# A change to a kernel

A Trainium2 kernel in raw Bass. Each change is traced through the code before it is run; then its result is given, and at the end why.

## The inputs

The reference program's inputs, by name, type and shape:

~~~text
x: float32 [16, 128, 256]
ctx_2048: float32 [16, 128, 256]
mask_BxS2_bf1: bool [16, 128]
mask_Bx1xSxS2_ff0: float32 [16, 1, 128, 128]
mask_BxS2_ik0: int32 [16, 128]
L0_xattn_ln1_w: float32 [256]
L0_xattn_ln1_b: float32 [256]
L0_xattn_q_w: float32 [256, 256]
L0_xattn_q_b: float32 [256]
L0_xattn_k_w: float32 [256, 256]
L0_xattn_k_b: float32 [256]
L0_xattn_v_w: float32 [256, 256]
L0_xattn_v_b: float32 [256]
L0_xattn_cproj_w: float32 [256, 256]
L0_xattn_cproj_b: float32 [256]
L0_xattn_ln2_w: float32 [256]
L0_xattn_ln2_b: float32 [256]
L0_xattn_fc_w: float32 [256, 1024]
L0_xattn_fc_b: float32 [1024]
L0_xattn_proj_w: float32 [1024, 256]
L0_xattn_proj_b: float32 [256]
L1_xattn_Wq: float32 [256, 256]
L1_xattn_bq: float32 [256]
L1_xattn_Wk: float32 [256, 64]
L1_xattn_bk: float32 [64]
L1_xattn_Wv: float32 [256, 64]
L1_xattn_bv: float32 [64]
L1_xattn_Wo: float32 [256, 256]
L1_xattn_bo: float32 [256]
L1_xattn_gamma: float32 [256]
L1_xattn_beta: float32 [256]
L2_xattn_q_w: float32 [256, 256]
L2_xattn_q_b: float32 [256]
L2_xattn_kv_w: float32 [256, 512]
L2_xattn_kv_b: float32 [512]
L2_xattn_out_w: float32 [256, 256]
L2_xattn_out_b: float32 [256]
L2_xattn_postnorm_w: float32 [256]
L2_xattn_mlp_w1: float32 [256, 1024]
L2_xattn_mlp_b1: float32 [1024]
L2_xattn_mlp_w2: float32 [1024, 256]
L2_xattn_mlp_b2: float32 [256]
L3_xattn_Wq: float32 [256, 256]
L3_xattn_Wk: float32 [256, 256]
L3_xattn_Wv: float32 [256, 256]
L3_xattn_Wo: float32 [256, 256]
L3_xattn_ln_gamma: float32 [256]
L3_xattn_ln_beta: float32 [256]
L3_xattn_gate: float32 [1]
~~~

## The kernel

This version passes the check below. Parts that the changes do not touch are left out, as marked.

~~~python
from contextlib import ExitStack
import numpy as np
import concourse.bass as bass
from concourse import mybir
B = 16
T = 128
D = 256
DT = D // 128
INNER = 4 * D
FT = INNER // 128
G = 2
GT = G * T
# ... lines 13 to 19 left out
class Layer:
    def __init__(self, name, heads, head, kv_heads, key_tiles, unit, scale, eps, ln_x=False, ln_c=False,
# ... lines 22 to 32 left out
        for key, tiles, width in [("q", DT, D), ("k", DT, self.kc), ("v", DT, self.kc), ("o", DT, D)] + (
                [("f", DT, INNER), ("m", FT, D)] if mlp else []):
            self.place[key] = (first, tiles, width)
            first += tiles * width
# ... lines 37 to 49 left out
VECTORS = {
# ... lines 51 to 60 left out
def chunks_of(layer):
    found = []
    shapes = dict(q=(D, D), k=(D, layer.kc), v=(D, layer.kc), kv=(D, 2 * layer.kc), o=(D, D), f=(D, INNER),
                  m=(INNER, D))
    for key in MATRICES[layer.name]:
        tall, broad = shapes[key]
        for tile in range(tall // 128):
            for c0 in range(0, broad, 512):
                found.append((layer.name, key, tile, c0, min(512, broad - c0)))
    return found
# ... lines 71 to 77 left out
def side_work(i):
# ... lines 79 to 81 left out
    if real(x) and (layer_of(x).ln_x or layer_of(x).ln_c):
        work.append((("SX", x), 0.0))
    if real(w):
        work += [(("V", w, k), 1.45 if layer_of(w).kc == D else 1.3) for k in range(layer_of(w).key_tiles)]
    if real(x) and (layer_of(x).ln_x or layer_of(x).ln_c):
        work.append((("NX", x), 0.0))
    if real(x):
        work.append((("TX", x), 0.5))
    if real(m) and layer_of(m).mlp:
        work += [(("F", m, c), 1.45) for c in range(FT // 2)]
    if real(x) and not layer_of(x).load_ct:
        work.append((("TC", x), 0.5))
    if real(x):
        work.append((("Q", x), 1.45))
# ... lines 96 to 98 left out
    if real(w) and layer_of(w).float_mask:
        work.append((("MK", w), 0.0))
    if real(a):
        if layer_of(a).name != "L3":
            work.append((("RB", a), 0.0))
        work.append((("TO", a), 0.5))
    if real(m) and layer_of(m).mlp:
        work.append((("M", m, 0), 2.9))
    if real(a):
        work.append((("O", a), 1.45))
    if real(m) and layer_of(m).mlp:
        work.append((("M", m, 1), 2.9))
    if real(a) and layer_of(a).name != "L3":
        work.append((("NP", a), 0.0))
        if layer_of(a).mlp:
            work += [(("MB", a), 0.0), (("TL", a), 0.5)]
    return work
def spread(i):
    places = 2 * len(layer_of(i).units)
    found = [[] for _ in range(places)]
    work = side_work(i)
    total, done, at, low, placed = sum(c for _, c in work), 0.0, 0, {}, {}
    for key, cost in work:
        want = int(done / total * places) if total else 0
        low = {"F": 0, "V": 1, "TO": 4, "O": placed.get("TO", 0) + 2, "Q": placed.get("TX", 0) + 2,
               "K": placed.get("TC", 0) + 2, "TL": placed.get("O", 0) + 2,
               "M": placed.get("F", 0) + 2}.get(key[0], 0)
        if key[0] == "F" and key[2] > 0:
# ... lines 127 to 133 stand in the diff
    def __init__(self, sem, step=1):
        self.sem, self.step, self.count, self.risen = sem, step, {}, set()
    def plan(self, keys):
        for key in keys:
            assert key not in self.count, key
            self.count[key] = len(self.count) + 1
    def rise(self, key):
        assert key in self.count and key not in self.risen, key
        self.risen.add(key)
        return self.sem, self.step
    def at(self, key):
        return self.step * self.count[key]
def xattn_program(nc, ins, out):
    F32, F32R, BF16 = mybir.dt.float32, mybir.dt.float32r, mybir.dt.bfloat16
    ALU, ACT, AX = mybir.AluOpType, mybir.ActivationFunctionType, mybir.AxisListType
    ctx = ExitStack()
    with ctx:
        def sb(name, shape, dt=F32):
            return ctx.enter_context(nc.sbuf_tensor(name, shape, dt))
# ... lines 153 to 155 left out
        def signal(name, step=1):
            signals.append(Signal(ctx.enter_context(nc.semaphore(name)), step))
# ... lines 158 to 185 left out
        o_t = sb("o_t", [128, 2, 256])
        m_neg = sb("m_neg", [128, 2, 8])
        m_parts = sb("m_parts", [128, 2, 128], BF16)
        m_rows = sb("m_rows", [128, 2, 128], BF16)
# ... lines 190 to 198 left out
        ident_b = sb("ident_b", [128, 128], BF16)
# ... lines 200 to 214 left out
        ps_d = [ctx.enter_context(nc.psum_tensor(f"ps_d{i}", [128, 512], F32)) for i in range(2)]
# ... lines 216 to 224 left out
        N = len(units)
        first_unit = [units.index((i,) + layer_of(i).units[0]) for i in range(ITERS)]
        last_unit = [first_unit[i] + len(layer_of(i).units) - 1 for i in range(ITERS)]
        before = {i: [key for key, _ in side_work(i)] for i in (-2, -1)}
        beside = {}
        for i in range(ITERS):
            for p, keys in enumerate(spread(i)):
                beside[first_unit[i] + p // 2, p % 2] = keys
        behind = [key for key, _ in side_work(ITERS)]
        side = before[-2] + before[-1] + [key for n in range(N) for h in range(2) for key in beside[n, h]] + behind
        def in_psum(key):
            return key[0] in ("F", "V", "TX", "TC", "Q", "K", "TO", "M", "O", "TL") or key[0:2] == ("W", "L3")
        uses = [key for key in side if in_psum(key) and not (key[0] == "M" and key[2] == 1)]
        use_of = {key: n for n, key in enumerate(uses)}
        projected = [key for key in side if key[0] in ("Q", "K")]
        temps = [key for key in side if key[0] in ("TX", "TC", "TO", "TL", "F", "Q", "K")]
# ... lines 241 to 252 stand in the diff
        late_keys = [key for key in chunk_keys if key[1] != "L0"]
        def low_by_dve(key):
            return key[1] == "L3" or key[2] == "q" or key[1] == "L0" and key[2] in ("k", "v", "o")
        def low_made(key):
            g = s_out[use_of[key] % 2] if key[1] == "L3" else w_lo_dve if low_by_dve(key) else w_lo
            return g.sem, g.at(key)
        def last_low(layer, matrices):
            return low_made([key for key in of_layer[layer.name] if key[2] in matrices][-1])
        def last_key_load(i):
            layer = layer_of(i)
            return (i, layer.key_tiles - 1, len(K_SLOTS) - 1) if layer.float_mask else (i, "bias")
        def home_of_m(key):
            return ("M", key[1], 0) if key[0] == "M" else key
        def bank(key):
            return ps_s[use_of[home_of_m(key)] % 2]
        def temp(key):
            return t32[temp_of[key] % 4]
        def temp_free(key):
# ... lines 271 to 278 stand in the diff
        const_ready.plan(["eye_b", "select", "mask_f", "count", "bias0", "bias1", "inverse", "ok", "factors"])
        cleared = signal("cleared")
        cleared.plan(["no_max", "v0", "v1", "k0", "k1", "one0", "one1"])
        tanh_ready = signal("tanh_ready")
        tanh_ready.plan(["gate"])
        const_loaded = signal("const_loaded", 16)
        const_loaded.plan(["u8", "i32", "gate"])
        bias_stored = signal("bias_stored", 16)
        bias_stored.plan(["bias", "ok"])
        factor_loaded = signal("factor_loaded", 16)
        factor_loaded.plan(["ok"])
        cols_loaded = {layer.name: signal(f"cols_loaded_{layer.name}", 16) for layer in LAYERS}
        vectors_ready = signal("vectors_ready")
        vectors_ready.plan(["L0", "L1", "L2"])
        v_bias_stored = signal("v_bias_stored", 16)
        v_bias_stored.plan(["v"])
        first_loaded = {key: signal(f"first_loaded_{n}", 16) for n, key in enumerate(of_layer["L0"])}
# ... lines 296 to 314 left out
        z_less = [signal(f"z_less{f}") for f in range(2)]
# ... lines 316 to 329 left out
        mt_full, mt_out = signal("mt_full"), signal("mt_out")
        pv_full, pv_out = signal("pv_full"), signal("pv_out")
        ot_full, ot_out = signal("ot_full"), signal("ot_out")
        step_sem = ctx.enter_context(nc.semaphore("vector_step"))
# ... lines 334 to 345 left out
        for key in of_layer["L0"]:
            first_loaded[key].plan(["chunk"])
        for n, key in enumerate(late_keys):
# ... lines 349 to 358 left out
        for g in z_less:
            g.plan([n for n in range(N) if is_masked(n)])
# ... lines 361 to 380 left out
        for g in (m_ready, mt_full, mt_out):
            g.plan([n for n in range(N) if not is_masked(n)])
        for g in (pv_full, pv_out, ot_full, ot_out):
            g.plan(range(N))
        def weight(key, layer):
            start, tiles, width = layer.place[key]
            of = w_big if layer.mlp else w_small
            return [t[:, start:start + tiles * width].rearrange("p (k n) -> p k n", k=tiles) for t in of]
# ... lines 389 to 416 left out
        def staged(key):
            width = key[5]
            if key[1] != "L0":
                return raw[late_keys.index(key) % 2][:, 0:width]
# ... lines 421 to 429 left out
            return probs[:].rearrange("p a b -> p (a b)")[:, 256 * n:256 * n + width]
        def homes(key, part):
            _, name, matrix, tile, c0, width = key
# ... lines 433 to 441 left out
            return [(of, to[:, c0:c0 + width])]
        def turned_homes(key, part):
            _, name, matrix, tile, c0, width = key
            layer = LAYERS[int(name[1])]
            d, found = bank(key), []
            for into in range(DT):
                of = d[:, 128 * into:128 * into + 128]
                if matrix in ("q", "k"):
                    n = 128 // layer.head
                    to = by_dimension(weight(matrix, layer)[part][:, into, :], layer.heads)
                    found.append((by_head(of, layer), to[:, n * tile:n * (tile + 1), :]))
                else:
                    found.append((of, weight(matrix, layer)[part][:, into, 128 * tile:128 * tile + 128]))
            return found
        def column_loads(layer):
            c, v, name, found = cols[layer.name], VECTORS[layer.name], layer.prefix, []
            for key, col in (("w1", W1_COL), ("b1", B1_COL)):
                if key in v:
                    of = ins[name + v[key]].rearrange("(c p) -> p c", p=128)
                    found.append((c[:, col:col + of.shape[1]], of))
            if "q" in v:
                of = ins[name + v["q"]].rearrange("(h d) -> d h", d=layer.head)
                per = 128 // layer.heads
                for t in range(DT):
                    found.append((c[:, Q_COL + t:Q_COL + t + 1], of[per * t:per * t + per, :].unsqueeze(2)))
                if "kv" in v:
                    of = ins[name + v["kv"]].rearrange("(h d e) -> e d h", d=layer.head, e=2)[0]
                    found.append((rows[layer.name, "v"][:], v_bias_dram.partition_broadcast(128)))
                else:
                    of = ins[name + v["k"]].rearrange("(h d) -> d h", d=layer.head)
                    found.append((rows[layer.name, "v"][:], ins[name + v["v"]].partition_broadcast(128)))
                per = layer.k_rows // layer.kv_heads
                for t in range(layer.k_tiles):
                    found.append((c[0:layer.k_rows, K_COL + t:K_COL + t + 1],
                                  of[per * t:per * t + per, :].unsqueeze(2)))
            for key in ("o", "m", "gamma", "beta"):
                if key in v:
                    found.append((rows[layer.name, key][:], ins[name + v[key]].partition_broadcast(128)))
            for key, col in (("w2", W2_COL), ("b2", B2_COL), ("f", F_COL)):
                if key in v:
                    of = ins[name + v[key]].rearrange("(c p) -> p c", p=128)
                    found.append((c[:, col:col + of.shape[1]], of))
            return found
# ... lines 485 to 488 left out
        with nc.Block() as block:
            @block.sync
            def _(sp):
                def load_first(key):
                    _, name, matrix, tile, c0, width = key
                    sp.dma_start(staged(key), ins[LAYERS[0].prefix + MATRICES[name][matrix]][
                        128 * tile:128 * tile + 128, c0:c0 + width]).then_inc(*first_loaded[key].rise("chunk"))
                def load_chunk(key):
                    _, name, matrix, tile, c0, width = key
                    n = late_keys.index(key)
                    sp.wait_ge(*low_made(late_keys[n - 2] if n >= 2 else of_layer["L0"][15 + 2 * n]))
                    sp.dma_start(staged(key), ins[name + "_xattn_" + MATRICES[name][matrix]][
                        128 * tile:128 * tile + 128, c0:c0 + width]).then_inc(*raw_loaded[n % 2].rise(key))
# ... lines 502 to 517 left out
                def stack_queries(i):
# ... lines 519 to 523 left out
                    for n, (p0, slot, count) in enumerate(Q_SLOTS):
# ... lines 525 to 527 left out
                def stack_keys(i):
                    layer, s, g = layer_of(i), i % 2, i % GROUPS
                    part = layer.head * layer.kv_heads * GT
                    for k in range(layer.key_tiles):
                        sp.wait_ge(k_written[s][k].sem, k_written[s][k].at(i))
                        for n, (p0, slot, count) in enumerate(K_SLOTS):
# ... lines 534 to 544 left out
                def store_ct(i):
                    if layer_of(i).store_ct:
                        sp.wait_ge(lo_ready.sem, lo_ready.at(("TC", i)))
                        for n, (x, t) in enumerate((("hi", c_hi), ("lo", c_lo))):
# ... lines 549 to 607 left out
            def _(pe):
                def split_product(to, lhs, rhs, start=True, stop=True):
                    n = len(lhs)
                    for i, (a, b) in enumerate(zip(lhs, rhs)):
                        for j, (x, w) in enumerate(((a[0], b[0]), (a[0], b[1]), (a[1], b[0]))):
# ... lines 613 to 636 left out
                def projection(key, matrix, source, width):
                    d = take(key)
                    hi, lo = weight(matrix, layer_of(key[1]))
                    for b in range(G):
                        cut = slice(b * T, b * T + T)
                        last = split_product(d[:, b * width:(b + 1) * width],
# ... lines 643 to 654 left out
                def side_step(key):
# ... lines 656 to 692 left out
                    elif kind == "TO":
                        pe.wait_ge(ot_out.sem, ot_out.at(last_unit[i]))
# ... lines 695 to 713 left out
                            last = split_product(d[:, j * GT:(j + 1) * GT],
                                                 [(hi[:, kt, cut], lo[:, kt, cut]) for kt in range(DT)],
                                                 [(p_hi[:, kt, :], p_lo[:, kt, :]) for kt in range(DT)])
                        last.then_inc(*s_full.rise(key))
                    elif kind == "M":
                        b = key[2]
                        if b == 0:
                            pe.wait_ge(lo_ready.sem, lo_ready.at(("F", i, FT // 2 - 1)))
                            take(key)
                        d = bank(key)
                        hi, lo = weight("m", layer_of(i))
                        cut = slice(b * T, b * T + T)
                        last = split_product(d[:, b * D:(b + 1) * D],
                                             [(hid_hi[:, j, cut], hid_lo[:, j, cut]) for j in range(FT)],
# ... lines 728 to 740 stand in the diff
                    U, KT = layer.unit, layer.key_tiles
                    if n == first_unit[i] and f == 0:
                        pe.wait_ge(q_stacked[s].sem, q_stacked[s].at((i, 2)))
                        pe.wait_ge(k_stacked[s].sem, k_stacked[s].at(last_key_load(i)))
                        if i - GROUPS in masked and i < 2 * GROUPS + 2:
                            pe.wait_ge(bias_cleared.sem, bias_cleared.at(s))
                        if i < 2:
                            pe.wait_ge(cleared.sem, cleared.at("one1"))
                    if n >= 1:
                        pe.wait_ge(a_out.sem, a_out.at((n - 1, f)))
                    for j in range(U // 2):
                        h = h0 + f * (U // 2) + j
                        last = nc.tensor.matmul(
                            ps_a[f][:, j * KT * T:(j + 1) * KT * T], q_stack(i)[0:ROWS, h, cut],
                            k_stack(i)[0:ROWS, :, h // layer.group, cut] if KT == 2 else
                            k_stack(i)[0:ROWS, 0, h // layer.group, cut])
# ... lines 757 to 764 stand in the diff
                    layer, cut = layer_of(i), slice(b * T, b * T + T)
                    pe.wait_ge(mt_out.sem, mt_out.at(n))
                    for f in range(2):
                        if n >= 1:
                            pe.wait_ge(b_out.sem, b_out.at((n - 1, f)))
                        d = ps_b[f]
                        for j in range(4):
                            u, k = (j, f) if layer.key_tiles == 2 else (4 * f + j, 0)
                            to = d[:, j * T:(j + 1) * T]
                            nc.tensor.matmul(to, k_stack(i)[0:ROWS, k, (h0 + u) // layer.group, cut],
                                             q_stack(i)[0:ROWS, h0 + u, cut], start=True, stop=False)
                            last = nc.tensor.matmul(to, select[:, u, :], m_rows[:, n % 2, :], start=False, stop=True)
                        last.then_inc(*b_full.rise((n, f)))
                def turn_scores(n):
                    for f in range(2):
                        if n >= 1:
                            pe.wait_ge(b_out.sem, b_out.at((n - 1, f)))
                        pe.wait_ge(z_less[f].sem, z_less[f].at(n))
                        for j in range(4):
                            last = nc.tensor.transpose(ps_b[f][:, j * T:(j + 1) * T],
                                                       z_half(n, f)[:, j * T:(j + 1) * T], ident[:])
                        last.then_inc(*b_full.rise((n, f)))
                def weighted_values(n):
                    i, b, h0 = units[n]
                    layer, KT = layer_of(i), layer_of(i).key_tiles
                    if n == first_unit[i]:
                        for k in range(KT):
                            key = ("V", i, k)
# ... lines 793 to 799 stand in the diff
                            e = probs[:, (2 * n + half) % 4, j * T:(j + 1) * T]
                            last = nc.tensor.matmul(
                                d[32 * (u % 4):32 * (u % 4) + 32, (u // 4) * T:(u // 4) * T + T],
                                stationary_values(i, b * KT + k, (h0 + u) // layer.group), e, start=k == 0,
                                stop=k == KT - 1)
# ... lines 805 to 811 stand in the diff
                pe.wait_ge(eye_ready.sem, eye_ready.at("eye"))
                for key in before[-2] + before[-1]:
                    side_step(key)
# ... lines 815 to 835 stand in the diff
                        for key in beside[n, 1]:
                            side_step(key)
                for key in behind:
                    side_step(key)
            @block.scalar
            def _(act):
                def full(key):
                    act.wait_ge(s_full.sem, s_full.at(key))
                    return bank(key)
                def left(key):
                    return s_out[use_of[key] % 2].rise(key)
                def evacuate(key, layer, w_col=None, b_col=None):
                    to = temp(key)
                    if temp_of[key] >= 4:
                        act.wait_ge(*temp_free(key))
                    d = full(key)
                    if w_col is None:
                        nc.scalar.activation(flat(to[:]), d[:], ACT.Copy).then_inc(*left(key))
# ... lines 854 to 861 left out
                def side_step(key):
                    kind, i = key[0], key[1]
                    if kind == "W":
                        layer = LAYERS[int(key[1][1])]
                        scale = layer.scale if key[2] == "q" else 1.0
                        if key[1] == "L3":
                            full(key)
                            for of, to in turned_homes(key, 0):
                                last = nc.scalar.activation(to, of, ACT.Copy, scale=scale)
# ... lines 871 to 877 left out
                        for of, to in homes(key, 0):
                            last = nc.scalar.activation(to, of, ACT.Copy, scale=scale)
# ... lines 880 to 943 left out
                def load_ct(i):
                    if layer_of(i).load_ct:
# ... lines 946 to 948 left out
                        for n, (x, t) in enumerate((("hi", c_hi), ("lo", c_lo))):
# ... lines 950 to 955 left out
                        act.dma_start(mask_tok[i % 2][:], ins["mask_Bx1xSxS2_ff0"].rearrange("b o q k -> b (o q) k")[
                            g * G:g * G + G, :, :].rearrange("b q k -> q b k")).then_inc(
                            *mask_loaded[i % 2].rise(i))
                def load_residual(i):
                    if i >= 2:
                        act.wait_ge(y_stored[i % 2].sem, y_stored[i % 2].at(i - 2))
                    if i < 2:
                        act.wait_ge(*low_made(of_layer["L0"][11 if i == 0 else -1]))
                    if i >= GROUPS:
                        act.wait_ge(y_stored[i % 2].sem, y_stored[i % 2].at(i - GROUPS))
                    act.dma_start(x_tok[i % 2][:], tokens(x_dram[i // GROUPS], i)).then_inc(
                        *residual_loaded[i % 2].rise(i))
                def load_columns(layer):
                    g = cols_loaded[layer.name]
# ... lines 970 to 975 stand in the diff
                        z = z_half(n, 1)[:, j * T:(j + 1) * T]
                        last = nc.scalar.activation(z, z, ACT.Identity, scale=-1.0, bias=m_neg[:, n % 2, 4 + j:5 + j])
                    last.then_inc(*z_less[1].rise(n))
                load_columns(LAYERS[0])
                act.wait_ge(const_loaded.sem, const_loaded.at("gate"))
                nc.scalar.activation(gate[:, 1:2], gate[:, 0:1], ACT.Tanh).then_inc(*tanh_ready.rise("gate"))
                act.wait_ge(eye_ready.sem, eye_ready.at("half"))
                nc.scalar.activation(act_spare[:, 1:2], minus_half[:, 0:1], ACT.Exp)
                for key in before[-2] + before[-1]:
                    side_step(key)
                for key in of_layer["L0"][8:14]:
                    _, name, matrix, tile, c0, width = key
                    act.dma_start(staged(key), ins[LAYERS[0].prefix + MATRICES[name][matrix]][
                        128 * tile:128 * tile + 128, c0:c0 + width]).then_inc(*first_loaded[key].rise("chunk"))
                with nc.allow_non_contiguous_dma(reason="a few hundred elements, once"):
                    act.dma_start(v_bias_dram.unsqueeze(1), ins["L2_xattn_kv_b"].rearrange(
                        "(n e) -> n e", e=2)[:, 1:2]).then_inc(*v_bias_stored.rise("v"))
# ... lines 993 to 1010 stand in the diff
                                                 scale=-1.0 if is_masked(n) and f else 1.0).then_inc(
                                *b_out.rise((n, f)))
                        if n == first_unit[units[n][0]]:
                            if real(units[n][0] - 1):
                                load_residual(units[n][0] - 1)
                            if real(units[n][0] + 1):
                                load_mask(units[n][0] + 1)
# ... lines 1018 to 1030 stand in the diff
            @block.vector
            def _(dve):
                def full(key):
                    dve.wait_ge(s_full.sem, s_full.at(key))
                    return bank(key)
                def left(key):
                    return s_out[use_of[home_of_m(key)] % 2].rise(home_of_m(key))
                def tick():
                    steps["n"] += 1
                    return step_sem, 1
                def here():
                    dve.wait_ge(step_sem, steps["n"])
                def norm_stats(f, i, source, eps, square):
                    for b in range(G):
# ... lines 1045 to 1073 left out
                def side_step(key):
                    kind, i = key[0], key[1]
                    if kind == "W" and key[1] == "L3":
                        scale = LAYERS[3].scale if key[2] == "q" else 1.0
                        dve.wait_ge(w_hi.sem, w_hi.at(key))
                        for n, ((of, lo), (_, hi)) in enumerate(zip(turned_homes(key, 1), turned_homes(key, 0))):
# ... lines 1080 to 1157 left out
                    elif kind == "MK":
# ... lines 1159 to 1197 left out
                def maxima(n):
                    i, b, h0 = units[n]
                    layer = layer_of(i)
                    U, p = layer.unit, n % 2
                    if layer.float_mask:
                        if n == first_unit[i]:
                            dve.wait_ge(mask_clamped.sem, mask_clamped.at(i))
                        if is_masked(n - 2):
                            dve.wait_ge(b_full.sem, b_full.at((n - 2, 1)))
                        for f in range(2):
                            dve.wait_ge(a_full.sem, a_full.at((n, f)))
                            nc.vector.tensor_copy(spare[:, f:f + 1], minus_half[:, 0:1])
                            for j in range(4):
                                u = 4 * f + j
                                last = nc.vector.tensor_tensor_reduce(
                                    out=z_half(n, f)[:, j * T:(j + 1) * T], in0=ps_a[f][:, j * T:(j + 1) * T],
                                    in1=mask_tok[i % 2][:, b, :], scale=1.0, scalar=-LARGEST, op0=ALU.add,
                                    op1=ALU.max, accum_out=m_neg[:, p, u:u + 1])
                                if j < 3:
                                    last.then_inc(*tick())
# ... lines 1218 to 1223 stand in the diff
                            in_=ps_a[f][:].rearrange("p (h k) -> p h k", h=U // 2), axis=AX.X, op=ALU.max,
                            negate=True).then_inc(*a_out.rise((n, f)))
                    dve.wait_ge(a_out.sem, a_out.at((n, 1)))
                    nc.vector.tensor_copy(m_parts[:, p, 0:U], m_neg[:, p, 0:U]).then_inc(*tick())
                    here()
                    nc.vector.tensor_tensor(out=m_parts[:, p, 8:8 + U], in0=m_neg[:, p, 0:U], in1=m_parts[:, p, 0:U],
                                            op=ALU.subtract).then_inc(*m_ready.rise(n))
                def divide(n):
                    i, b, h0 = units[n]
                    layer = layer_of(i)
                    U, HD = layer.unit, layer.head
                    if n == first_unit[i] and i >= 2:
# ... lines 1236 to 1243 stand in the diff
                        out=by_head(heads_out[i % 2][:, b, h0 * HD:(h0 + U) * HD], layer), in0=d[:, :, 0:HD],
                        in1=r_inv[:, n % 2, 0:U].unsqueeze(2).broadcast_to([128, U, HD]), op=ALU.mult).then_inc(
                        *ot_out.rise(n))
                def clear_and_mask():
                    for s in range(2):
                        nc.vector.memset(values[s][:], 0.0).then_inc(*cleared.rise(f"v{s}"))
                    nc.vector.memset(m_parts[:], 0.0).then_inc(*cleared.rise("no_max"))
                    for s in range(2):
                        nc.vector.memset(f32(stacks[s][:, 32 * GT:48 * GT]), 0.0).then_inc(*cleared.rise(f"k{s}"))
                    for s in range(2):
                        nc.vector.memset(stacks[s][PR:PR + 1, 0:16 * GT], 1.0).then_inc(*cleared.rise(f"one{s}"))
                    dve.wait_ge(eye_ready.sem, eye_ready.at("eye"))
                    nc.vector.tensor_copy(ident_b[:], ident[:]).then_inc(*const_ready.rise("eye_b"))
                    nc.vector.tensor_tensor(
# ... lines 1258 to 1277 left out
                    nc.vector.tensor_scalar(q, q, layer.scale, None, ALU.mult).then_inc(
                        *vectors_ready.rise(layer.name))
                def later_vectors():
                    scale_query_bias(LAYERS[1])
                    dve.wait_ge(factor_loaded.sem, factor_loaded.at("ok"))
                    dve.wait_ge(tanh_ready.sem, tanh_ready.at("gate"))
                    nc.vector.tensor_scalar(gate[:, 2:2 + B], gate[:, 2:2 + B], gate[:, 1:2], None,
                                            ALU.mult).then_inc(*const_ready.rise("factors"))
                for key in before[-2][0:-2]:
                    side_step(key)
                scale_query_bias(LAYERS[0])
                for key in before[-2][-2:]:
                    side_step(key)
                clear_and_mask()
# ... lines 1292 to 1297 stand in the diff
                    for s in range(2):
                        if n == first_unit[2 * GROUPS - 1 + s] + 1:
                            dve.wait_ge(b_full.sem, b_full.at((n - 2, 1)))
                            nc.vector.memset(stacks[s][PR:PR + 1, 40 * GT:48 * GT], 0.0).then_inc(
# ... lines 1302 to 1314 stand in the diff
            def _(pool):
                def power(f, i):
                    pool.wait_ge(spread_ready[f].sem, spread_ready[f].at(i))
                    nc.gpsimd.tensor_tensor(out=rstd[f][:], in0=variance[f][:], in1=minus_half[:],
                                            op=ALU.pow).then_inc(*rstd_ready[f].rise(i))
                def low_half(key, hi, lo):
                    pool.wait_ge(hi_ready.sem, hi_ready.at(key))
                    nc.gpsimd.tensor_tensor(out=lo, in0=temp(key)[:], in1=f32(hi), op=ALU.subtract).then_inc(
                        *lo_ready.rise(key))
                def side_step(key):
                    kind, i = key[0], key[1]
                    if kind == "W" and not low_by_dve(key):
                        pool.wait_ge(w_hi.sem, w_hi.at(key))
                        pairs = list(zip(homes(key, 1), homes(key, 0)))
# ... lines 1329 to 1376 left out
                        nc.gpsimd.tensor_tensor(out=x_tok[s][:], in0=x_tok[s][:],
                                                in1=repeat(rows[layer_of(i).name, "m"][:], G), op=ALU.add).then_inc(
                            *mlp_bias_added.rise(i))
                def scores_less_maxima(n):
                    pool.wait_ge(a_out.sem, a_out.at((n, 0)))
                    z = z_half(n, 0).rearrange("p (h k) -> p h k", h=4)
                    nc.gpsimd.tensor_tensor(out=z, in0=z, in1=m_neg[:, n % 2, 0:4].unsqueeze(2).broadcast_to(
                        [128, 4, T]), op=ALU.subtract).then_inc(*z_less[0].rise(n))
                nc.gpsimd.memset(ident[:], 0.0).then_inc(*eye_ready.rise("zero"))
                nc.gpsimd.memset(minus_half[:], -0.5).then_inc(*eye_ready.rise("half"))
                pool.wait_ge(eye_ready.sem, eye_ready.at("half"))
                nc.gpsimd.affine_select(out=ident[:], in_=ident[:], compare_op=ALU.not_equal, fill=1.0, base=0,
                                        pattern=[[-1, 128]], channel_multiplier=1).then_inc(*eye_ready.rise("eye"))
                for key in before[-2] + before[-1]:
# ... lines 1391 to 1398 stand in the diff
                    side_step(key)
def kernel(**inputs):
    import numpy as _np
    import concourse.bacc as _bacc
    from concourse import mybir as _mybir
    from concourse.bass_utils import run_bass_kernel_spmd as _run
    nc = _bacc.Bacc("TRN2", target_bir_lowering=False, num_devices=1)
    arrays, ins = {}, {}
    for name, a in inputs.items():
        a = _np.ascontiguousarray(a)
        if a.dtype == _np.bool_:
            a = a.view(_np.uint8)
        arrays[f"in_{name}_dram"] = a
        ins[name] = nc.dram_tensor(f"in_{name}_dram", a.shape, _mybir.dt.from_np(a.dtype), kind="ExternalInput").ap()
# ... lines 1413 to 1416 left out
~~~

## The check

Each version is built for the chip and then run in the instruction-level simulator with its race detector on. The run must end, and the outputs must be finite and agree with the reference within bounds. A version can fail by a data race, a semaphore race, a deadlock, NaN or inf, wrong values, a read of memory that it has not written, or a refusal by the build. The simulator fills memory that was never written with NaN and refuses most reads of bytes that still belong to an earlier tile. The race detector takes semaphore waits and drains, with what follows from them, as order. Queue order serves between TensorE's matmuls and transposes, except in the row-tile case below; on another engine it does not order a compute instruction's write after an earlier compute instruction's read, whatever the distance. It also counts as data races, when nothing orders them, two engines on one PSUM bank and 32-partition quadrant, reads included; two matmuls from different row tiles of one tiling mode into one bank and quadrant; and two Pool instructions in which different Q7 cores both read or both write the same 16 partitions, the cores being counted from each operand's start partition. A wait on an engine's compute instruction covers its earlier compute instructions. Most reads of SBUF or PSUM bytes last written under another tensor's name are refused, padding included.

## Change 1, to the kernel above

~~~diff
--- before.py
+++ after.py
@@ -127,7 +127,7 @@
             want = placed["F"]
         at = min(max(at, want, low), places - 1)
         placed[key[0]] = at
-        found[at].append(key)
+        found[min(at, places - 4) if key[0] == "MK" else at].append(key)
         done += cost
     return found
 class Signal:
@@ -241,12 +241,6 @@
         temp_of = {key: n for n, key in enumerate(temps)}
         def is_masked(n):
             return 0 <= n < N and layer_of(units[n][0]).float_mask
-        att_uses = []
-        for n in range(N + 2):
-            att_uses += [("MT", n)] if n < N and not is_masked(n) else []
-            att_uses += [("OT", n - 2)] if n >= 2 else []
-            att_uses += [("PV", n - 1)] if 1 <= n <= N else []
-        att_use_of = {key: n for n, key in enumerate(att_uses)}
         halves = [(n, f) for n in range(N) for f in range(2)]
         chunk_keys = [key for key in side if key[0] == "W"]
         of_layer = {layer.name: [("W",) + c for c in CHUNKS[layer.name]] for layer in LAYERS}
@@ -271,8 +265,8 @@
             was = temps[temp_of[key] - 4]
             g = parts_ready if was[0] in ("Q", "K") else lo_ready
             return g.sem, g.at(was)
-        def att_bank(key):
-            return ps_d[att_use_of[key] % 2]
+        outputs_place, maxima_place = ps_d[0][:, 0:256], ps_d[0][:, 256:320].bitcast(BF16)
+        values_place = ps_d[1][:, 0:256]
         eye_ready = signal("eye_ready")
         eye_ready.plan(["zero", "half", "eye"])
         const_ready = signal("const_ready")
@@ -728,13 +722,6 @@
                                              [(hi[:, j, :], lo[:, j, :]) for j in range(FT)])
                         if b == 1:
                             last.then_inc(*s_full.rise(key))
-                def att_take(key):
-                    n = att_use_of[key]
-                    if n >= 2:
-                        kind, u = att_uses[n - 2]
-                        g = {"MT": mt_out, "PV": pv_out, "OT": ot_out}[kind]
-                        pe.wait_ge(g.sem, g.at(u))
-                    return att_bank(key)
                 def scores_for_maxima(n, f):
                     i, b, h0 = units[n]
                     layer, s, cut = layer_of(i), i % 2, slice(b * T, b * T + T)
@@ -757,8 +744,11 @@
                     last.then_inc(*a_full.rise((n, f)))
                 def turn_maxima(n):
                     pe.wait_ge(m_ready.sem, m_ready.at(n))
-                    d = att_take(("MT", n))
-                    nc.tensor.transpose(d[:, 0:64].bitcast(BF16), m_parts[:, n % 2, :], ident_b[:]).then_inc(
+                    if n >= 1 and not is_masked(n - 1):
+                        pe.wait_ge(mt_out.sem, mt_out.at(n - 1))
+                    if n >= 4:
+                        pe.wait_ge(ot_out.sem, ot_out.at(n - 4))
+                    nc.tensor.transpose(maxima_place, m_parts[:, n % 2, :], ident_b[:]).then_inc(
                         *mt_full.rise(n))
                 def scores_less_maxima(n):
                     i, b, h0 = units[n]
@@ -793,7 +783,9 @@
                             g = s_out[use_of[key] % 2]
                             pe.wait_ge(g.sem, g.at(key))
                     pe.wait_ge(b_out.sem, b_out.at((n, 1)))
-                    d = att_take(("PV", n))
+                    if n >= 1:
+                        pe.wait_ge(pv_out.sem, pv_out.at(n - 1))
+                    d = values_place
                     for k in range(KT):
                         for u in range(layer.unit):
                             half, j = (k, u) if KT == 2 else (u // 4, u % 4)
@@ -805,7 +797,11 @@
                     last.then_inc(*pv_full.rise(n))
                 def turn_outputs(n):
                     pe.wait_ge(pv_out.sem, pv_out.at(n))
-                    d = att_take(("OT", n))
+                    if n >= 1:
+                        pe.wait_ge(ot_out.sem, ot_out.at(n - 1))
+                    if n + 2 < N and not is_masked(n + 2):
+                        pe.wait_ge(mt_out.sem, mt_out.at(n + 2))
+                    d = outputs_place
                     for j in range(layer_of(units[n][0]).unit // 4):
                         last = nc.tensor.transpose(d[:, j * T:(j + 1) * T], o_t[:, n % 2, j * T:(j + 1) * T], ident[:])
                     last.then_inc(*ot_full.rise(n))
@@ -815,21 +811,24 @@
                 for f in range(2):
                     scores_for_maxima(0, f)
                 pe.wait_ge(const_ready.sem, const_ready.at("select"))
+                turn_maxima(0)
+                for f in range(2):
+                    scores_for_maxima(1, f)
                 for n in range(N + 2):
-                    if n < N and not is_masked(n):
-                        turn_maxima(n)
-                    if n + 1 < N:
+                    for key in beside[n, 0] if n < N else ():
+                        side_step(key)
+                    if n >= 2:
+                        turn_outputs(n - 2)
+                    if n + 1 < N and not is_masked(n + 1):
+                        turn_maxima(n + 1)
+                    if n + 2 < N:
                         for f in range(2):
-                            scores_for_maxima(n + 1, f)
+                            scores_for_maxima(n + 2, f)
                     if n < N:
-                        for key in beside[n, 0]:
-                            side_step(key)
                         if is_masked(n):
                             turn_scores(n)
                         else:
                             scores_less_maxima(n)
-                    if n >= 2:
-                        turn_outputs(n - 2)
                     if 1 <= n <= N:
                         weighted_values(n - 1)
                     if n < N:
@@ -970,6 +969,9 @@
                     for n, (to, of) in enumerate(column_loads(layer)):
                         with nc.allow_non_contiguous_dma(reason="a few hundred elements, once in a layer"):
                             act.dma_start(to, of).then_inc(*g.rise(n))
+                def keep_maxima(n):
+                    act.wait_ge(mt_full.sem, mt_full.at(n))
+                    nc.scalar.activation(m_rows[:, n % 2, :], maxima_place, ACT.Copy).then_inc(*mt_out.rise(n))
                 def maxima_less_scores(n):
                     act.wait_ge(a_out.sem, a_out.at((n, 1)))
                     for j in range(4):
@@ -993,18 +995,17 @@
                 load_columns(LAYERS[1])
                 load_columns(LAYERS[3])
                 act.wait_ge(*last_low(LAYERS[0], ("o",)))
+                keep_maxima(0)
                 for n in range(N + 1):
                     if n == first_unit[11]:
                         act.wait_ge(v_bias_stored.sem, v_bias_stored.at("v"))
                         act.wait_ge(mlp_bias_added.sem, mlp_bias_added.at(GROUPS - 1))
                         load_columns(LAYERS[2])
-                    if n < N and not is_masked(n):
-                        act.wait_ge(mt_full.sem, mt_full.at(n))
-                        nc.scalar.activation(m_rows[:, n % 2, :], att_bank(("MT", n))[:, 0:64].bitcast(BF16),
-                                             ACT.Copy).then_inc(*mt_out.rise(n))
                     if n < N:
                         for key in beside[n, 0]:
                             side_step(key)
+                        if n + 1 < N and not is_masked(n + 1):
+                            keep_maxima(n + 1)
                         for f in range(2):
                             act.wait_ge(b_full.sem, b_full.at((n, f)))
                             nc.scalar.activation(probs[:, (2 * n + f) % 4, :], ps_b[f][:], ACT.Exp,
@@ -1018,13 +1019,13 @@
                     if n:
                         act.wait_ge(pv_full.sem, pv_full.at(n - 1))
                         width = layer_of(units[n - 1][0]).unit * 32
-                        nc.scalar.activation(o_t[:, (n - 1) % 2, 0:width], att_bank(("PV", n - 1))[:, 0:width],
+                        nc.scalar.activation(o_t[:, (n - 1) % 2, 0:width], values_place[:, 0:width],
                                              ACT.Copy).then_inc(*pv_out.rise(n - 1))
-                    if is_masked(n + 1):
-                        maxima_less_scores(n + 1)
                     if n < N:
                         for key in beside[n, 1]:
                             side_step(key)
+                    if is_masked(n + 2):
+                        maxima_less_scores(n + 2)
                 load_residual(ITERS - 1)
                 for key in behind:
                     side_step(key)
@@ -1218,6 +1219,8 @@
                             last.then_inc(*a_out.rise((n, f)))
                         return
                     for f in range(2):
+                        if is_masked(n - 2):
+                            dve.wait_ge(z_less[f].sem, z_less[f].at(n - 2))
                         dve.wait_ge(a_full.sem, a_full.at((n, f)))
                         nc.vector.tensor_reduce(
                             out=m_neg[:, p, f * (U // 2):(f + 1) * (U // 2)],
@@ -1236,8 +1239,11 @@
                         dve.wait_ge(s_full.sem, s_full.at(("TO", i - 2)))
                     if n == first_unit[i] and i == 1:
                         dve.wait_ge(bias_stored.sem, bias_stored.at("ok"))
-                    dve.wait_ge(ot_full.sem, ot_full.at(n))
-                    d = att_bank(("OT", n))[:, 0:U * 32].rearrange("p (h e) -> p h e", e=32)
+                    if n + 3 < N and not is_masked(n + 3):
+                        dve.wait_ge(mt_out.sem, mt_out.at(n + 3))
+                    else:
+                        dve.wait_ge(ot_full.sem, ot_full.at(n))
+                    d = outputs_place[:, 0:U * 32].rearrange("p (h e) -> p h e", e=32)
                     nc.vector.reciprocal(r_inv[:, n % 2, 0:U].unsqueeze(2), d[:, :, HD:HD + 1]).then_inc(*tick())
                     here()
                     nc.vector.tensor_tensor(
@@ -1292,6 +1298,7 @@
                 for key in before[-1]:
                     side_step(key)
                 maxima(0)
+                maxima(1)
                 for n in range(N + 2):
                     if n == first_unit[1]:
                         later_vectors()
@@ -1302,13 +1309,14 @@
                                 *bias_cleared.rise(s))
                     if n == first_unit[12]:
                         scale_query_bias(LAYERS[2])
-                    if n + 1 < N:
-                        maxima(n + 1)
-                    for h in range(2):
-                        if h == 1 and n >= 2:
-                            divide(n - 2)
-                        for key in beside[n, h] if n < N else ():
-                            side_step(key)
+                    for key in beside[n, 0] if n < N else ():
+                        side_step(key)
+                    if n + 2 < N:
+                        maxima(n + 2)
+                    if n >= 2:
+                        divide(n - 2)
+                    for key in beside[n, 1] if n < N else ():
+                        side_step(key)
                 for key in behind:
                     side_step(key)
             @block.gpsimd
@@ -1391,8 +1399,8 @@
                     side_step(key)
                 for n in range(N):
                     for h in range(2):
-                        if h == 0 and is_masked(n + 1):
-                            scores_less_maxima(n + 1)
+                        if h == 1 and is_masked(n + 2):
+                            scores_less_maxima(n + 2)
                         for key in beside[n, h]:
                             side_step(key)
                 for key in behind:
~~~

### Trace

**Step 1, hunks in order.**
- `spread`: "MK" goes to `min(at, places - 4)`.
- `att_uses` and `att_use_of` removed.
- `att_bank` replaced: outputs `ps_d[0][:, 0:256]`, maxima `ps_d[0][:, 256:320]` as BF16, values `ps_d[1][:, 0:256]`.
- `att_take` removed, with its waits on `mt_out`, `pv_out`, `ot_out`.
- `turn_maxima`, `weighted_values`, `turn_outputs`: explicit waits.
- PE loop: maxima scores run two units ahead, maxima turns one ahead.
- ACT: `keep_maxima(0)` before the loop, `keep_maxima(n + 1)` inside, `maxima_less_scores(n + 2)` at the trip's end.
- DVE `maxima`: added `z_less` waits. `divide`: waits `mt_out.at(n + 3)` or `ot_full`. Its loop is reordered, with `maxima(1)` before it.
- Pool: `scores_less_maxima(n + 2)` at h == 1.

**Step 2, shapes and operands.** 256:320 is 64 fp32 words, so 128 BF16 columns: the 128x128 BF16 transpose fits, starts on a word, and has an even run. Outputs need at most 2*128 = 256 columns. Everything lies inside the 512-column bank. Values have a whole bank. Only PE writes these places; ACT and DVE read them, which is legal. The transposes do not accumulate, so a maxima turn that clears written-bits between an outputs turn and its DVE read leaves the data, as the Trainium skill says in its PSUM page.

**Step 3, bank ps_d[0]: PE, ACT and DVE share it.** Can PE write while ACT reads? Trip 2 on PE: OT(0), then MT(3). OT(0) waits `pv_out(0)` and `mt_out(2)`; MT(2) was turned in trip 1, so ACT is out. MT(3) waits `mt_out(2)`. Middle trip n: OT(n-2) waits `ot_out(n-3)` and `mt_out(n)`; MT(n+1) waits `mt_out(n)` and `ot_out(n-3)`. Every earlier reader has left by then.

Can DVE read OT(n-2) while PE writes MT(n+1) or ACT reads it? `divide(k)` with k = n-2 waits `mt_out.at(k + 3)` = MT(n+1). ACT gives that after `mt_full(n+1)`, which covers OT(n-2), issued earlier on PE. DVE therefore reads last. The next writer, OT(n-1), waits `ot_out(n-2)`.

**Step 4, the same at mask edges.** If k+3 is masked, no MT follows OT(k) in that trip. DVE waits `ot_full(k)`, and ACT's read of MT(k+2) ended before OT(k) through `mt_out.at(n + 2)`. If k+2 is masked too, the last MT is at most k+1, and OT(k-1) or an earlier one had waited for it. The first MT after the masked run, m, skips `mt_out(m-1)` but waits `ot_out(m-4)` and follows OT(m-3), whose DVE reader waits `mt_out(m)`. At the end, k+3 >= N takes the `ot_full` branch. The keys looked up in `mt_out` are unmasked and below N, so they are in its plan. The bank is clean.

**Step 5, ps_d[1] and o_t.** `weighted_values(n)` waits `pv_out(n-1)`: one writer, one reader, alternating. ACT writes `o_t[:, (n-1) % 2]` after `pv_full(n-1)`. PE issued OT(n-3) in the trip before and OT(n-2) just ahead of those values, so the read of that slot is covered.

**Step 6, m_parts and m_rows with the longer lead.** `maxima(n+2)` rewrites the m_parts slot of n. It first waits `a_full((n+2, f))`; PE issues those scores after `turn_maxima(n+1)`, hence after `turn_maxima(n)`. The same wait proves PE passed `m_ready(n)`, so DVE's own reads of m_neg for n are complete; this matters because DVE queue order does not order a write after a read. ACT writes `m_rows[(n+1) % 2]` in trip n, whose last reader is `scores_less_maxima(n-1)`; ACT waited `b_full((n-1, 1))` in trip n-1. Ordered.

**Step 7, m_neg and z around masked units.** Masked n+2 over masked n: `if is_masked(n - 2)` waits `b_full((n, 1))`, behind both `z_less` waits on PE. Unmasked over masked: the new `z_less[f].at(n - 2)` waits. With U = 4, f = 1 writes columns 2:4, which Pool reads, but `z_less[0]` was waited at f = 0. With U = 8 the halves match. The definition of `z_half` is left out; the `b_full((n-2, 1))` wait fits two slots by parity.

**Step 8, r_inv.** `divide(k)` rewrites the slot read by divide(k-2). Both branches of its wait cover OT(k), which waited `ot_out(k-1)`. Ordered.

**Step 9, prologue.** PE: scores(0), "select", `turn_maxima(0)` on `m_ready(0)`, scores(1) on `a_out((0, f))`. DVE: `maxima(0)`, `maxima(1)`. ACT: `keep_maxima(0)`. Trip 0 on PE: MT(1) needs `m_ready(1)` and `mt_out(0)`; scores(2) need `a_out((1, f))`. All are issued earlier elsewhere.

**Step 10, cycle in a middle trip n?** PE needs `m_ready(n+1)`, `a_out(n+1)` and `ot_out(n-3)` from DVE trip n-1, and `mt_out(n)` and `pv_out(n-2)` from ACT trip n-1. DVE `maxima(n+2)` needs PE scores of trip n and, if masked, `b_full((n, 1))`; PE reaches `turn_scores(n)` with `z_less(n)` made in trip n-2. `divide(n-2)` needs `mt_out(n+1)`; ACT does that before exp(n), and PE turned it before `scores_less_maxima(n)`. ACT's final `maxima_less_scores(n+2)` needs `a_out((n+2, 1))`, before divide on DVE. Pool's h == 1 call needs `a_out((n+2, 0))` of the same trip. Every arrow goes backward or down one trip; no cycle.

**Step 11, mask and stack deadlines.** Scores for a first unit F are now made in trip F-2 after side slot (F-2, 0). Slot `places - 4` is exactly (F-2, 0), and DVE runs it before `maxima(F)`, so MK is in time. Its load is issued by ACT in the previous layer iteration's first unit, after an exp that needs nothing later from DVE. A short iteration could break this. HD < 32 (column `HD:HD + 1` of 32) and 16 head slots in the query stack suggest at least two heads groups of 8 over two batches, four units; the class table is left out.

`bias_cleared(s)` is raised at DVE trip first_unit[15+s]+1, while PE wants it at first_unit[16+s]-2, which is first_unit[15+s]+2 with four units. That holds. TO has `low` 4, trip first+2; its `ot_out(last_unit)` comes from DVE trip first+1. In time.

**Step 12, queries and keys.** The prologue split (`before[-2][-2:]` around the query bias) indicates that Q and K are made two iterations ahead, so the one-unit advance fits. SP's order of stack loads is left out and cannot be checked.

**Step 13, weighing.** No fault has been found on the printed lines. The riskiest new access is DVE's read of `outputs_place` in the bank that also takes the maxima turn; `dve.wait_ge(mt_out.sem, mt_out.at(n + 3))` closes it, with `ot_out.at(n - 4)` on the writing side. The remaining doubt is a deadlock through the unseen SP order or z storage. The forecast is a pass.

Verdict before the run: it passes the check (chance of passing: 84 in 100).

### Result

The version passed the check. It also gave the right result on a Trainium2 chip.

## Why change 1 passed

A near version failed with a data race:

~~~text
PsumBankConflict: PSUM bank conflict (core 0): DVE READ(ps_d0) and the earlier Activation READ(ps_d0) both use PSUM bank 4, partitions 0-31, and nothing orders them: the earlier instruction is Activation instruction #72 and engine DVE is only synchronized with Activation instructions through #71.
Prior Instruction I-13382 : ACT Activation wait:S[mt_full]>=4 out=[dt.bfloat16@m_rows_set+128:[[256, 128], [1, 128]]] in=[dt.bfloat16@ps_d0_set+512:[[1024, 128], [1, 128]], 0, 1, 0] func=ActivationFunctionType.Copy  update:S[mt_out]++1
[cut]
~~~

From that version to this one:

~~~diff
--- before.py
+++ after.py
@@ -1220,4 +1220,6 @@
                         return
                     for f in range(2):
+                        if is_masked(n - 2):
+                            dve.wait_ge(z_less[f].sem, z_less[f].at(n - 2))
                         dve.wait_ge(a_full.sem, a_full.at((n, f)))
                         nc.vector.tensor_reduce(
@@ -1239,5 +1241,5 @@
                         dve.wait_ge(bias_stored.sem, bias_stored.at("ok"))
                     if n + 3 < N and not is_masked(n + 3):
-                        dve.wait_ge(mt_full.sem, mt_full.at(n + 3))
+                        dve.wait_ge(mt_out.sem, mt_out.at(n + 3))
                     else:
                         dve.wait_ge(ot_full.sem, ot_full.at(n))
~~~

The place most easily broken is bank `ps_d[0]`, which now holds both `outputs_place` (columns 0:256) and `maxima_place` (256:320). PE writes both, ACT reads the maxima and DVE reads the outputs. Disjoint columns do not help: by the check's statement and the PSUM page of the Trainium skill, two engines on one bank and quadrant conflict, reads included.

In a trip PE issues `turn_outputs(n - 2)`, then `turn_maxima(n + 1)`; ACT copies the latter in `keep_maxima(n + 1)`. `divide(k)` must therefore wait until ACT has finished with MT(k+3), and `dve.wait_ge(mt_out.sem, mt_out.at(n + 3))` does so. It also covers OT(k), since ACT's copy waited on `mt_full`, raised after OT(k) on PE. The other side is closed by `ot_out.at(n - 4)` before MT and by `mt_out.at(n + 2)` with `ot_out.at(n - 1)` before OT.

The near version waited on `mt_full.at(n + 3)`: PE was done, but ACT might still be reading. The message shows this: I-13382 waits `mt_full` >= 4, so it is the copy for unit 3 into slot 1 of `m_rows`, and DVE is synchronized only through Activation #71, not #72. The DVE instruction is not printed; likely it is the reciprocal of `divide(0)`. That the bank is the unit of conflict comes from the message and the skill page; the order comes from the code.

The trace in hindsight. Step 3 decided it: it named the DVE read beside ACT's maxima read and closed it with the wait on `mt_out.at(k + 3)`, where the near version had `mt_full`. The near version also lacked the `z_less` waits of step 7; they guard `m_neg`, not this bank, and the message does not concern them. Step 4 carries the same through masked units and the last trips.



Step 7 rested partly on the unseen `z_half`, step 11 on a guess of four units per iteration, and step 12 on the SP order and on what the prologue split suggests. The result settles the open doubts of step 13 for this version in the simulator: neither a deadlock through the SP order nor a fault in z storage was met. The chip run separately gave right values.

To carry over. When a change packs regions read by two engines into one PSUM bank and quadrant, check that whichever read comes later is ordered after the completion of the other engine's read, by waits or drains and what follows from them, and not merely after the producer's write, even where the columns are disjoint.
